# A change to a kernel

A Trainium2 kernel in raw Bass. Each change is traced through the code before it is run; then its result is given, and at the end why.

## The inputs

From the reference program:

~~~python
kernel_name = 'mk_decoder_postln_d1_seqx_r4_4de6a4'
~~~

The reference program's inputs, by name, type and shape:

~~~text
x: float32 [4, 512, 512]
itok_BxS_13_99985: int32 [4, 512]
ctx_2048: float32 [4, 512, 512]
L0_attn_Wq: float32 [512, 512]
L0_attn_Wk: float32 [512, 512]
L0_attn_Wv: float32 [512, 512]
L0_attn_Wo: float32 [512, 512]
L0_attn_Wg1: float32 [512, 32]
L0_attn_Wg2: float32 [32, 512]
L0_attn_norm_weight: float32 [512]
L0_ffn_gate_weight: float32 [128, 512]
L0_ffn_gate_up_proj: float32 [48, 384, 512]
L0_ffn_down_proj: float32 [48, 512, 192]
L0_ffn_old_to_new: int32 [128]
~~~

## The kernel

This version passes the check below. Parts that the changes do not touch are left out, as marked.

~~~python
from contextlib import ExitStack
import numpy as np
import concourse.bass as bass
from concourse import mybir
F32 = mybir.dt.float32
F32R = mybir.dt.float32r
BF16 = mybir.dt.bfloat16
F16 = mybir.dt.float16
I32 = mybir.dt.int32
U32 = mybir.dt.uint32
ALU = mybir.AluOpType
ACT = mybir.ActivationFunctionType
AX = mybir.AxisListType
P = 128
D = 512
KC = D // P
NB, SEQ = 4, 512
CH = SEQ // P
TOK = NB * SEQ
NT = TOK // P
H, HD = 16, 32
# ... lines 22 to 24 left out
LN_EPS, RMS_EPS = 1e-5, 1e-6
E1 = 4
VOCAB = 25000
PER = VOCAB // E1
SLOT_T = NT + E1 - 1
SLOTS = SLOT_T * P
OLD, E2, TOPK = 128, 48, 8
HALF_D = D // 2
FI = 192
CAP = 192
HALF = CAP // 2
# ... lines 36 to 44 stand in the diff
TAKEN = -3e38
ATTN_PACK = [("eye", P, (P,)), ("cos", P, (CH, HD)), ("sin", P, (CH, HD)), ("dk", P, (H,)), ("lam", P, (G,)), ("nw", P, (KC,)),
             ("dq", P, (G, P)), ("block", P, (P,)), ("wg1", P, (KC, RANK))]
SORT_PACK = [("before", P, (P,)), ("ids", P, (NT,)), ("tile_no", P, (SLOT_T,)), ("n_iota", P, (E2,)),
             ("ab_iota", P, (NA + NBB,)), ("place_no", GE * NA, (NBB,)), ("diag8", GE * NA, (GE,))]
def pack_rows(arrays, parts):
    out = np.zeros((P, sum(int(np.prod(shape)) for _, _, shape in parts)), np.float32)
    at = 0
    for name, rows, shape in parts:
        n = int(np.prod(shape))
        out[0:rows, at:at + n] = arrays.pop(name).reshape(rows, n)
        at += n
    return out
def shape_constants():
# ... lines 59 to 74 left out
    c = {
# ... lines 76 to 79 left out
        "tile_no": np.broadcast_to(np.arange(SLOT_T), (P, SLOT_T)),
# ... lines 81 to 86 left out
    c["spare"] = (TOK + i[:, None] + P * (np.arange(SLOT_T)[None, :] % 2)).astype(np.int32)
    return c
def build(nc, d):
    with ExitStack() as ctx:
        def sb(name, shape, dt=F32):
            return ctx.enter_context(nc.sbuf_tensor(name, shape, dt))
        def sem(name):
            return ctx.enter_context(nc.semaphore(name))
        def sem2(name):
            return [sem(name + "_even"), sem(name + "_odd")]
# ... lines 97 to 109 left out
        def whole(t):
            return t[(slice(None),) * len(t.shape)]
        arena = sb("arena", [P, ARENA])
        cut = [0]
        def take(name, shape, dt=F32):
            words = int(np.prod(shape[1:])) * mybir.dt.size(dt) // 4
            at, cut[0] = cut[0], cut[0] + (words + 7) // 8 * 8
            assert cut[0] <= ARENA, (name, cut[0])
# ... lines 118 to 124 left out
        x1_d = nc.dram_tensor("x1_rows", (TOK + SPARE, D), F32, kind="Internal").ap()
        x2_d = nc.dram_tensor("x2_rows", (TOK + SPARE, ROW), F32, kind="Internal").ap()
        y_d = nc.dram_tensor("y_rows", (TOK + SPARE, D), F32, kind="Internal").ap()
# ... lines 128 to 130 left out
        before, ids, tile_no, n_iota, ab_iota, place_no, diag8 = unpack("sort_pack", SORT_PACK)
        raw = sb("raw", [P, 4, KC, D])
        w_hi = sb("w_hi", [P, 4, KC, D], F32R)
        w_lo = sb("w_lo", [P, 4, KC, D], F32R)
# ... lines 135 to 140 left out
        zero = sb("zero", [P, D])
        minus_half = sb("minus_half", [P, H])
# ... lines 143 to 182 left out
        dest_i = sb("dest_i", [P, NT], U32)
        ids_i = sb("ids_i", [P, NT], I32)
        spare_i = sb("spare_i", [P, SLOT_T], I32)
        name_to = sb("name_to", [P, 1], U32)
        name_of = sb("name_of", [P, 1], I32)
        eid_f = sb("eid_f", [P, SLOT_T])
        eid_i = sb("eid_i", [P, SLOT_T], I32)
        cut[0] = 0
        slot_token = sb("slot_token", [P, SLOT_T], I32)
        idx_g = sb("idx_g", [P, 2], I32)
        idx_s = sb("idx_s", [P, 2], I32)
# ... lines 194 to 199 left out
        x2o = take("x2o", [P, 4, ROW])
# ... lines 201 to 225 left out
        place = take("place", [P, NT, E2])
# ... lines 227 to 243 left out
        ha_hi, ha_lo, hc, hc_hi = by_parity(x_hi), by_parity(x_lo), by_parity(o_hi), by_parity(o_lo)
        place_token = take("place_token", [HALF, E2, 2], I32)
        cidx_g = take("cidx_g", [HALF, 2, 2], I32)
        cidx_s = take("cidx_s", [HALF, 2, 2], I32)
        xg = take("xg", [HALF, 2, 2, ROW])
        xgT = take("xgT", [P, 2, KC, CAP])
        w_col = take("w_col", [HALF, 2, 2])
        sig_a = take("sig_a", [P, CAP]); sig_c = take("sig_c", [P, CAP])
        g_a = take("g_a", [P, CAP]); g_c = take("g_c", [P, CAP])
        h_a = take("h_a", [P, 2, CAP])
        h_c = take("h_c", [P, 2, CAP])
# ... lines 255 to 261 stand in the diff
        PQ, PK, PV, PT, PS0, PO, PM = 0, 1, 2, 3, 4, 6, 7
        attn_in = sem("attn_in"); late_in = sem("late_in"); sort_in = sem("sort_in"); gate_in = sem("gate_in"); ctx_in = sem("ctx_in"); wqk_in = sem("wqk_in"); wv_in = sem("wv_in"); wo_in = sem("wo_in")
        w_high = sem("w_high"); w_split = sem("w_split"); x_high = sem("x_high"); x_split = sem("x_split")
        o_high = sem("o_high")
        xT_in = sem2("xT_in")
        x_in = sem2("x_in")
        setup = sem("setup"); zeroed = sem("zeroed"); sort_v = sem("sort_v"); sort_p = sem("sort_p")
        slot_sorted = sem("slot_sorted"); slots_cleared = sem("slots_cleared"); slots_named = sem("slots_named"); name_set = sem("name_set")
        rows_cleared = sem("rows_cleared")
        v_made = sem("v_made"); q_made = sem("q_made"); k_made = sem("k_made")
        v_copied = sem("v_copied"); q_sig = sem("q_sig"); k_sig = sem("k_sig")
# ... lines 273 to 284 left out
        ve_made = sem("ve_made"); rstd_made = sem("rstd_made"); x1_made = sem("x1_made"); x1_kept = sem2("x1_kept")
        slot_token_in = sem("slot_token_in"); idx_g_set = sem("idx_g_set"); idx_s_set = sem("idx_s_set"); x1_got = sem2("x1_got")
        xg1_turned = sem("xg1_turned"); xg1_copied = sem("xg1_copied"); s_made = sem("s_made"); s_sig = sem("s_sig")
        s_silu = sem("s_silu"); h1_made = sem("h1_made"); h1_turned = sem("h1_turned"); h1_copied = sem("h1_copied")
        y1_made = sem("y1_made"); r2_made = sem("r2_made")
        x2_made = sem("x2_made")
        x2_turned = sem("x2_turned"); x2T_copied = sem("x2T_copied"); lg_made = sem("lg_made")
        router_v = sem("router_v"); rstep = sem("weights_v"); w_inverted = sem("w_inverted"); es_made = sem("es_made"); routed = sem("routed"); x2_kept = sem2("x2_kept")
        pick_v = sem("pick_v"); wo_scaled = sem("wo_scaled")
        wnat_in = sem("wnat_in"); tab_v = sem("tab_v"); pos_made = sem("pos_made"); hot_made = sem("hot_made")
        tab_made = sem("tab_made"); tab_cut = sem("tab_cut"); places_kept = sem("places_kept")
        c_half = sem("c_half"); tstep = sem("place_v"); hot_parts = sem("hot_parts")
        tab_masked = sem("tab_masked"); tab_step = sem("tab_step"); passed = sem("passed")
# ... lines 298 to 305 stand in the diff
                step(0, c, c == 0, False)
            with eng.Fori(0, NB - 1) as i:
                for c in range(2, CH):
                    step(i, c, False, False)
                for c in range(2):
                    step(i + 1, c, False, False)
            for c in range(2, CH):
                step(NB - 1, c, False, c == CH - 1)
        def split_ahead(b, c):
            return not (isinstance(b, int) and b == NB - 1 and c >= 2)
        def next_of(b, c):
# ... lines 317 to 319 left out
        def at_least(eng, s, n):
            if not (isinstance(n, int) and n <= 0):
                eng.wait_ge(s, n)
        def settle(eng):
            eng.sem_inc(passed, 1)
# ... lines 325 to 328 left out
        def slot_tiles(eng, step):
            for n in range(5):
                step(n, n % 2, n // 2, 2, n % 4)
            with eng.Fori(0, (SLOT_T - 7) // 4) as i:
                for m in range(5, 9):
                    step(4 * i + m, m % 2, 2 * i + m // 2, 2, m % 4)
            for n in range(SLOT_T - 2, SLOT_T):
                step(n, n % 2, n // 2, SLOT_T - 1 - n, n % 4)
        def experts(eng, step, between=None):
            for n in range(3):
                step(n, n % 2, n // 2, 2)
            with eng.Fori(0, NG - 1) as g:
# ... lines 341 to 352 left out
        def _(sp):
            sp.dma_start(whole(packs["sort_pack"]), d["sort_pack"]).then_inc(sort_in, 16)
# ... lines 355 to 359 left out
            sp.dma_start(whole(packs["attn_pack"]), d["attn_pack"]).then_inc(attn_in, 16)
# ... lines 361 to 365 left out
            sp.dma_start(whole(decay), d["decay"]).then_inc(late_in, 16)
# ... lines 367 to 372 left out
            def spare_rows():
                for k in range(2):
                    r = TOK + k * P
                    sp.dma_start(x1_d[r:r + P, :], zero[:, :]).then_inc(x1_kept[k], 16)
                    sp.dma_start(x2_d[r:r + P, 0:D], zero[:, :]).then_inc(rows_cleared, 16)
                    sp.dma_start(x2_d[r:r + P, D:ROW], zero[:, 0:E2]).then_inc(rows_cleared, 16)
                    sp.dma_start(y_d[r:r + P, :], zero[:, :]).then_inc(rows_cleared, 16)
            def store_x1(b, c):
                t = 4 * b + c
                sp.wait_ge(x1_made, t + 1)
                sp.dma_start(x1_d[bass.ds(P * t, P), :], x1o[:, c % 2, :]).then_inc(x1_kept[c % 2], 16)
            def a_tile(b, c, first, last):
                t = 4 * b + c
                if not first and not last:
# ... lines 387 to 393 stand in the diff
                    sp.dma_start(whole(raw), d["ctxw"]).then_inc(ctx_in, 16)
                if not (isinstance(t, int) and t < 2):
                    store_x1(*last_of(*last_of(b, c)))
                    sp.dma_start(x_res[:, c % 2, :], d["x"][bass.ds(P * t, P), :]).then_inc(x_in[c % 2], 16)
            tiles_of_a(sp, a_tile)
            sp.wait_ge(slots_named, 16 * NT)
            sp.dma_start(slot_token[:, :], token_of_slot_d.rearrange("(p j) a -> p (j a)", p=P)).then_inc(slot_token_in, 16)
            store_x1(NB - 1, CH - 2)
            store_x1(NB - 1, CH - 1)
            def load_up(n, p, k):
                at_least(sp, gu_made[p], k)
                sp.dma_start(wgu[p], d["gu"][bass.ds(n, 1)].rearrange("a p k o -> (a p) k o")).then_inc(gu_in[p], 16)
            def load_down(n, p, k):
                at_least(sp, dn_split[p], k)
                sp.dma_start(wdn[p][:, 0, :], d["dn"][bass.ds(n, 1), 0:P, :].rearrange("a p h -> (a p) h")).then_inc(dn_in[p], 16)
                sp.dma_start(wdn[p][P // 2:P, 1, :], d["dn"][bass.ds(n, 1), P:FI, :].rearrange("a p h -> (a p) h")).then_inc(dn_in[p], 16)
# ... lines 410 to 419 left out
            sp.wait_ge(x2_kept[0], 16 * (SLOT_T - SLOT_T // 2))
            sp.wait_ge(x2_kept[1], 16 * (SLOT_T // 2))
            sp.dma_start(whole(wnat), x2_d[0:TOK, D:ROW].rearrange("(j p) n -> p j n", p=P)).then_inc(wnat_in, 16)
            def keep_places(g):
                rows = token_of_place_d[bass.ds(g * GE * CAP, GE * CAP), :]
                sp.wait_ge(tab_cut, g + 1)
                sp.dma_start(rows.rearrange("(r b) a -> r (b a)", b=NBB), tab_i[:, :]).then_inc(places_kept, 16)
                sp.wait_ge(places_kept, 16 * (g + 1))
                sp.dma_start(place_token[:, bass.ds(g * GE, GE), :], rows.rearrange("(n p h) a -> p n (h a)", n=GE, h=2))\
                  .then_inc(place_token_in, 16)
# ... lines 430 to 448 stand in the diff
                for i, (lhs, rhs) in enumerate(((a_hi, b_hi), (a_hi, b_lo), (a_lo, b_hi))):
                    if low and i == 2:
                        pe.wait_ge(*low)
                    for k in range(KC):
                        m = pe.matmul(out, lhs[:, k, :], rhs[:, k, :], start=(i == 0 and k == 0), stop=(i == 2 and k == KC - 1))
                        if between:
                            between(i * KC + k)
                return m
            def project(n, bank, made, done, b, c):
                t = 4 * b + c
                pe.wait_ge(x_split, t + 1)
                at_least(pe, done, t)
                three_passes(ps[:, bank, :], x_hi, x_lo, w_hi[:, n], w_lo[:, n]).then_inc(made, 1)
# ... lines 462 to 482 left out
            def project_o(b, c, now, cuts, between=None):
# ... lines 484 to 489 left out
                three_passes(ps[:, PM, :], o_hi, o_lo, w_hi[:, 3], w_lo[:, 3], between=between).then_inc(wo_made, 1)
# ... lines 491 to 574 left out
            def expert_of(j):
                return pe.value_load(eid_i[0:1, bass.ds(j, 1)], min_val=0, max_val=E1 - 1)
            def expert_part(w, e):
                return w[:, bass.ds(e, 1), :, :].rearrange("p a k n -> p (a k) n")
            def turn_x(p, k, place):
                pe.wait_ge(x1_got[p], 16 * (k + 1))
                at_least(pe, xg1_copied, 2 * k + p)
                for q in range(KC):
                    m = pe.transpose(ps[:, BT, q * P:(q + 1) * P], x1g[:, place, q * P:(q + 1) * P], eye[:, :])
                m.then_inc(xg1_turned, 1)
            def up(j, p, k):
# ... lines 586 to 588 left out
                for half in range(2):
                    cols = slice(half * HALF_D, (half + 1) * HALF_D)
                    three_passes(ps[:, BS + half, 0:HALF_D], x_hi, x_lo, expert_part(w_hi, e)[:, :, cols], expert_part(w_lo, e)[:, :, cols],
# ... lines 592 to 599 left out
            def turn_x2(p, k, place):
                pe.wait_ge(x2_made, 2 * k + p + 1)
                at_least(pe, x2T_copied, 2 * k + p)
                for q in range(KC):
                    m = pe.transpose(ps[:, BX, q * P:(q + 1) * P], x2o[:, place, q * P:(q + 1) * P], eye[:, :])
# ... lines 605 to 611 left out
            def b_tile(j, p, k, left, place):
# ... lines 613 to 616 left out
                if left:
                    turn_x(*after_it(p, k), (place + 1) % 4)
                turn_h(p, k, 1)
                if not is_first(j):
                    turn_x2(*before_it(p, k), (place - 1) % 4)
                pe.wait_ge(o_high, NT + 2 * k + p + 1)
                at_least(pe, r2_made, 2 * k + p)
                three_passes(ps[:, BY, :], o_hi, o_lo, expert_part(w_hi, e), expert_part(w_lo, e),
# ... lines 625 to 634 left out
            route((SLOT_T - 2) % 2, (SLOT_T - 2) // 2)
            turn_x2((SLOT_T - 1) % 2, (SLOT_T - 1) // 2, (SLOT_T - 1) % 4)
            route((SLOT_T - 1) % 2, (SLOT_T - 1) // 2)
            pe.wait_ge(tab_v, 2)
            pe.wait_ge(c_half, 2)
            for half in range(2):
                js = slice(half * NT // 2, (half + 1) * NT // 2)
                out = ps[:, half, 0:NT // 2 * E2]
                pe.matmul(out, before_b[:, :], sel[:, js, :].rearrange("p j n -> p (j n)"), start=True, stop=False)
                pe.matmul(out, ones_b[:, :], sel_so_far[:, :, js].rearrange("p n j -> p j n"),
# ... lines 645 to 675 left out
            def c_down(p, k):
                pe.wait_ge(dn_split[p], k + 1)
                pe.wait_ge(h_split, 2 * k + p + 1)
                at_least(pe, y_scaled[1 - p], 2 * (k + p))
                for h in range(2):
                    cols = slice(h * HALF, (h + 1) * HALF)
# ... lines 682 to 686 left out
                m.then_inc(dn_made[p], 1)
# ... lines 688 to 698 left out
        def _(act):
# ... lines 700 to 711 left out
            def a_tile(b, c, first, last):
# ... lines 713 to 715 left out
                for j in range(HG):
                    rows = slice(j * HD, (j + 1) * HD)
# ... lines 718 to 724 left out
                act.activation(whole(kT), ps[:, PT, :].rearrange("p (g t) -> p g t", g=G), ACT.Copy).then_inc(kT_copied, 1)
# ... lines 726 to 730 left out
                if not first:
                    act.wait_ge(o_turned, t)
                    at_least(act, wo_made, t - 1)
                    act.activation(whole(o_hi), ps[:, PT, :].rearrange("p (k t) -> p k t", k=KC), ACT.Copy).then_inc(o_high, 1)
# ... lines 735 to 745 left out
            def high_x(b, c):
# ... lines 747 to 749 left out
                act.activation(whole(x_hi), xT[:, c % 2], ACT.Copy).then_inc(x_high, 1)
# ... lines 751 to 755 left out
            act.activation(warm[:, :], minus_half[:, :], ACT.Sigmoid)
# ... lines 757 to 772 left out
            act.activation(whole(o_hi), ps[:, PT, :].rearrange("p (k t) -> p k t", k=KC), ACT.Copy).then_inc(o_high, 1)
# ... lines 774 to 776 left out
            def high_x1(p, k):
                act.wait_ge(xg1_turned, 2 * k + p + 1)
                at_least(act, s_made, 2 * (2 * k + p))
                act.activation(whole(x_hi).rearrange("p k t -> p (k t)"), ps[:, BT, :], ACT.Copy).then_inc(x_high, 1)
            def front(p, k):
                at_least(act, s_silu, 2 * (2 * k + p))
                for half in range(2):
                    cols = slice(half * HALF_D, (half + 1) * HALF_D)
                    act.wait_ge(s_made, 2 * (2 * k + p) + half + 1)
                    act.activation(sig_s[:, cols], ps[:, BS + half, 0:HALF_D], ACT.Sigmoid).then_inc(s_sig, 1)
            def copy_x2(p, k):
                act.wait_ge(x2_turned, 2 * k + p + 1)
                act.activation(whole(x2T).rearrange("p k t -> p (k t)"), ps[:, BX, :], ACT.Copy).then_inc(x2T_copied, 1)
# ... lines 790 to 792 left out
            def b_tile(j, p, k, left, place):
                act.wait_ge(h1_turned, 2 * k + p + 1)
                at_least(act, y1_made, 2 * k + p)
                act.activation(whole(o_hi).rearrange("p k t -> p (k t)"), ps[:, BH, :], ACT.Copy).then_inc(o_high, 1)
# ... lines 797 to 807 left out
            exps((SLOT_T - 2) % 2, (SLOT_T - 2) // 2)
            copy_x2((SLOT_T - 1) % 2, (SLOT_T - 1) // 2)
            exps((SLOT_T - 1) % 2, (SLOT_T - 1) // 2)
# ... lines 811 to 815 left out
            def scale_y(p, k):
                act.wait_ge(dn_made[p], k + 1)
                act.wait_ge(w_copied[p], k + 1)
                at_least(act, y_added[p], 32 * k)
                act.activation(ye[:, p, 0, :], ps[0:HALF, CY, :], ACT.Copy, scale=w_col[:, p, 0:1]).then_inc(y_scaled[p], 1)
            def c_expert(n, p, k, left):
# ... lines 822 to 828 left out
                if not first:
                    scale_y(1 - p, k - (1 - p))
                act.wait_ge(dn_in[p], 32 * (k + 1))
                at_least(act, dn_made[p], k)
                act.activation(wdn_hi[p][:, 0, :], wdn[p][:, 0, :], ACT.Copy)
                act.activation(wdn_hi[p][0:P // 2, 1, :], wdn[p][P // 2:P, 1, :], ACT.Copy)
                act.activation(wdn_hi[p][P // 2:P, 1, :], wdn[p][P // 2:P, 1, :], ACT.Copy).then_inc(dn_high, 1)
                act.wait_ge(h_made, 2 * (2 * k + p + 1))
                act.activation(ha_hi[:, p, :], h_a[:, p, :], ACT.Copy)
                act.activation(hc[0:P // 2, p, :], h_c[P // 2:P, p, :], ACT.Copy)
                act.activation(hc_hi[P // 2:P, p, :], h_c[P // 2:P, p, :], ACT.Copy).then_inc(h_high, 1)
# ... lines 840 to 855 stand in the diff
            dve.memset(zero[:, :], 0.0).then_inc(zeroed, 1)
            dve.wait_ge(sort_in, 32)
            dve.tensor_copy(tok_f[:, :], tok_i[:, :]).then_inc(sort_v, 1)
            dve.wait_ge(sort_v, 1)
            for e in range(E1 - 1):
                m = dve.tensor_scalar(ge[:, e, :], tok_f[:, :], float(PER * (e + 1)), None, ALU.is_ge)
            m.then_inc(sort_v, 1)
            dve.wait_ge(sort_v, 2)
            dve.tensor_scalar(onehot[:, 0, :], ge[:, 0, :], -1.0, 1.0, ALU.mult, ALU.add)
            dve.tensor_tensor(onehot[:, 1:E1 - 1, :], ge[:, 0:E1 - 2, :], ge[:, 1:E1 - 1, :], ALU.subtract)
            dve.tensor_copy(onehot[:, E1 - 1, :], ge[:, E1 - 2, :]).then_inc(sort_v, 1)
            dve.wait_ge(sort_p, 1)
            dve.tensor_copy(whole(total).rearrange("p e j -> p (e j)"), ps[:, PO, 64:64 + E1 * NT]).then_inc(sort_v, 1)
            dve.tensor_copy(whole(rank).rearrange("p e j -> p (e j)"), ps[:, PO, 0:E1 * NT]).then_inc(sort_v, 1)
            dve.wait_ge(sort_v, 5)
            for e in range(E1):
                m = dve.tensor_tensor_scan(cum[:, e, :], ones[:, 0:NT], total[:, e, :], 0.0, ALU.mult, ALU.add)
# ... lines 873 to 877 left out
            dve.tensor_tensor(whole(rank), whole(rank), whole(cum), ALU.add).then_inc(sort_v, 1)
            dve.wait_ge(sort_v, 8)
            dve.tensor_reduce(tiles[:, :], whole(lot), AX.X, ALU.add).then_inc(sort_v, 1)
            dve.tensor_tensor(whole(rank), whole(rank), whole(total), ALU.subtract).then_inc(sort_v, 1)
            dve.wait_ge(sort_v, 10)
            dve.tensor_tensor_scan(tiles_cum[:, :], ones[:, 0:E1], tiles[:, :], 0.0, ALU.mult, ALU.add).then_inc(sort_v, 1)
# ... lines 884 to 888 left out
            for e in range(1, E1 - 1):
                dve.wait_ge(sort_v, 13 + (e > 1))
                dve.scalar_tensor_tensor(eid_f[:, :], tile_no[:, :], tiles_cum[:, e:e + 1], eid_f[:, :], ALU.is_ge, ALU.add)\
# ... lines 892 to 894 left out
            for e in range(E1):
                m = dve.scalar_tensor_tensor(rank[:, e, :], rank[:, e, :], start[:, e:e + 1], onehot[:, e, :], ALU.add, ALU.mult)
            m.then_inc(sort_v, 1)
            dve.wait_ge(sort_v, 17)
            dve.tensor_reduce(dest[:, :], whole(rank).rearrange("p e j -> p j e"), AX.X, ALU.add).then_inc(sort_v, 1)
# ... lines 900 to 905 left out
            dve.scalar_tensor_tensor(dest_i[:, :], row_i[:, :], float(SLOT_T), slot_i[:, :], ALU.mult, ALU.add).then_inc(sort_v, 1)
# ... lines 907 to 912 left out
            def keep_router():
                dve.wait_ge(sort_p, 2)
                dve.tensor_copy(whole(router).rearrange("p k n -> p (k n)"), ps[:, PS0, 0:KC * E2]).then_inc(pick_v, 1)
                dve.tensor_scalar(kept_bias[:, :], ps[:, PS0, KC * E2:(KC + 1) * E2], -1.0, -NEG, ALU.add, ALU.mult).then_inc(pick_v, 1)
# ... lines 917 to 931 left out
            def rotated_sum(b, c, which):
# ... lines 933 to 941 left out
                dve.tensor_tensor(out[:, :], r1_[:, :], r2_[:, :], ALU.add).then_inc(done, 1)
# ... lines 943 to 948 left out
            def copy_o(b, c):
                t = 4 * b + c
                dve.wait_ge(o_high, t + 1)
                dve.tensor_tensor(whole(o_lo), ps[:, PT, :].rearrange("p (k t) -> p k t", k=KC), whole(o_hi).bitcast(F32),
                                  ALU.subtract).then_inc(oT_copied, 1)
            def layer_norm1(b, c):
# ... lines 955 to 958 left out
                dve.tensor_tensor(r1[:, :], ps[:, PM, :], x_res[:, c % 2, :], ALU.add).then_inc(r1_made, 1)
# ... lines 960 to 962 left out
                at_least(dve, rstd_made, t)
                settle(dve)
                dve.bn_aggr(mv1[:, :], stat1[:, :]).then_inc(mv_made, 1)
            def finish_x1(b, c):
                t = 4 * b + c
                dve.wait_ge(rstd_made, t + 1)
                dve.wait_ge(x1_kept[c % 2], 16 * (2 * b + c // 2 + 1))
                dve.tensor_scalar(x1o[:, c % 2, :], r1[:, :], mv1[:, 0:1], rstd1[:, 0:1], ALU.subtract, ALU.mult).then_inc(x1_made, 1)
            def a_tile(b, c, first, last):
# ... lines 972 to 974 left out
                dve.tensor_tensor(whole(q_decT), ps[:, PT, :].rearrange("p (g t) -> p g t", g=G), dq, ALU.mult)\
# ... lines 976 to 986 left out
                if c < CH - 1:
# ... lines 988 to 990 left out
                    dve.tensor_tensor(whole(state_add), ps[:, PM, :].rearrange("p (g t) -> p g t", g=G),
# ... lines 992 to 994 left out
                    if c:
                        dve.wait_ge(st_decayed, 2 * b + c)
                        dve.tensor_tensor(state[:, c % 2], whole(state_add), whole(state_dec), ALU.add).then_inc(st_new, 1)
                    else:
                        dve.tensor_copy(state[:, c % 2], whole(state_add)).then_inc(st_new, 1)
# ... lines 1000 to 1022 left out
                dve.tensor_reduce(ms[:, :], squares[:, :].rearrange("p (h i) -> p h i", h=H), AX.X, ALU.add).then_inc(ms_made, 1)
            def low_x(b, c):
                t = 4 * b + c
                dve.wait_ge(x_high, t + 1)
                dve.tensor_tensor(whole(x_lo), xT[:, c % 2], whole(x_hi).bitcast(F32), ALU.subtract).then_inc(x_split, 1)
            def low_part(n):
                return dve.tensor_tensor(w_lo[:, n], raw[:, n], w_hi[:, n].bitcast(F32), ALU.subtract)
# ... lines 1030 to 1053 left out
            def hidden(p, k, half):
                n = 2 * (2 * k + p) + half
                cols = slice(half * HALF_D, (half + 1) * HALF_D)
# ... lines 1057 to 1061 left out
            def route(p, k):
# ... lines 1063 to 1065 left out
                dve.tensor_tensor(logits[:, :], ps[:, BL, 0:E2], kept_bias[:, :], ALU.add).then_inc(router_v, 1)
                dve.wait_ge(router_v, v0 + 1)
                settle(dve)
                dve.max(top8[:, :], logits[:, :]).then_inc(router_v, 1)
                dve.wait_ge(router_v, v0 + 2)
                settle(dve)
                dve.match_replace(marked[:, :], top8[:, :], logits[:, :], TAKEN).then_inc(router_v, 1)
                dve.tensor_scalar(neg_max[:, :], top8[:, 0:1], -1.0, None, ALU.mult).then_inc(router_v, 1)
            def low_h(p, k):
                dve.wait_ge(o_high, NT + 2 * k + p + 1)
                dve.tensor_tensor(whole(o_lo).rearrange("p k t -> p (k t)"), ps[:, BH, :],
                                  whole(o_hi).bitcast(F32).rearrange("p k t -> p (k t)"), ALU.subtract).then_inc(h1_copied, 1)
            def low_x1(p, k):
                dve.wait_ge(x_high, NT + 2 * k + p + 1)
                dve.tensor_tensor(whole(x_lo).rearrange("p k t -> p (k t)"), ps[:, BT, :],
                                  whole(x_hi).bitcast(F32).rearrange("p k t -> p (k t)"), ALU.subtract).then_inc(xg1_copied, 1)
            def route_weights(p, k, place):
# ... lines 1083 to 1085 left out
                dve.tensor_scalar(not_chosen[:, :], marked[:, :], TAKEN / 2, -1.0, ALU.is_le, ALU.add).then_inc(rstep, 1)
                dve.wait_ge(es_made, 2 * k + p + 1)
                r0 = 5 * j
                dve.tensor_scalar(es1[:, :], es[:, :], -1.0, 1.0, ALU.mult, ALU.add).then_inc(rstep, 1)
# ... lines 1090 to 1099 left out
                dve.scalar_tensor_tensor(x2o[:, place, D:ROW], chosen[:, :], w_inv[:, 0:1], not_chosen[:, :], ALU.mult, ALU.add)\
                   .then_inc(routed, 1)
            def b_tile(j, p, k, left, place):
# ... lines 1103 to 1107 left out
                if is_later(j):
                    route_weights(p, k - 1, (place - 2) % 4)
                dve.wait_ge(y1_made, 2 * k + p + 1)
                at_least(dve, x2_made, 2 * k + p)
                dve.tensor_tensor(r2[:, :], ps[:, BY, :], x1g[:, place, :], ALU.add).then_inc(r2_made, 1)
                dve.wait_ge(r2_made, 2 * k + p + 1)
                dve.bn_stats(stat2[:, :], r2[:, :]).then_inc(stat_made, 1)
                dve.wait_ge(stat_made, NT + 2 * k + p + 1)
                settle(dve)
                dve.bn_aggr(mv2[:, :], stat2[:, :]).then_inc(mv_made, 1)
                if left:
                    hidden(*after_it(p, k), 0)
# ... lines 1120 to 1125 stand in the diff
            hidden(0, 0, 1)
            slot_tiles(dve, b_tile)
            for j in (SLOT_T - 2, SLOT_T - 1):
                route(j % 2, j // 2)
                route_weights(j % 2, j // 2, j % 4)
            def cut_table(g):
                dve.wait_ge(tab_made, g + 1)
                at_least(dve, tab_step, 2 * g)
                dve.tensor_tensor(whole(tab), ps[0:GE * NA, 6, 0:GE * NBB].rearrange("r (n b) -> r n b", n=GE),
                                  diag8[:, :].unsqueeze(2).to_broadcast([GE * NA, GE, NBB]), ALU.mult).then_inc(tab_masked, 1)
                dve.wait_ge(tab_masked, g + 1)
                at_least(dve, tab_cut, g)
                dve.tensor_reduce(tab_r[:, :], whole(tab).rearrange("r n b -> r b n"), AX.X, ALU.add).then_inc(tab_step, 1)
# ... lines 1139 to 1142 left out
                dve.scalar_tensor_tensor(tab_i[:, :], tab_r[:, :], float(TOK), tab_spare[:, :], ALU.add, ALU.add).then_inc(tab_cut, 1)
            dve.memset(before_b[:, :], 0.0).then_inc(c_half, 1)
            dve.wait_ge(c_half, 1)
            dve.tensor_scalar(before_b[:, :], before[:, :], -1.0, None, ALU.add)
# ... lines 1147 to 1149 left out
            dve.tensor_scalar(ids_h[:, :], ids[:, :], -float(TOK), None, ALU.add)
            dve.tensor_copy(ones_b[:, :], ones[:, :]).then_inc(c_half, 1)
            dve.wait_ge(wnat_in, 16)
            dve.tensor_scalar(whole(sel), whole(wnat), 0.0, None, ALU.is_ge)
            dve.tensor_scalar(sel_t[:, :, :], whole(wnat).rearrange("p j n -> p n j"), 0.0, None, ALU.is_ge).then_inc(tab_v, 1)
            dve.wait_ge(tab_v, 1)
            dve.tensor_tensor_scan(sel_so_far[:, :, :].rearrange("p n j -> p (n j)"), same_expert[:, :, :].rearrange("p n j -> p (n j)"),
                                   sel_t[:, :, :].rearrange("p n j -> p (n j)"), 0.0, ALU.mult, ALU.add).then_inc(tab_v, 1)
            def places(ns, done):
                for half in range(2):
                    js = slice(half * NT // 2, (half + 1) * NT // 2)
                    out = ps[:, half, 0:NT // 2 * E2].rearrange("p (j n) -> p j n", n=E2)[:, :, ns]
                    dve.wait_ge(pos_made, half + 1)
                    dve.scalar_tensor_tensor(ok[:, js, ns], out, float(CAP), sel[:, js, ns], ALU.is_lt, ALU.mult).then_inc(tstep, 1)
                    dve.wait_ge(tstep, done + 2 * half + 1)
                    dve.scalar_tensor_tensor(place[:, js, ns], out, 1.0, ok[:, js, ns], ALU.add, ALU.mult).then_inc(tstep, 1)
                dve.wait_ge(tstep, done + 4)
                dve.tensor_scalar(place_i[:, :, ns], place[:, :, ns], -1.0, None, ALU.add).then_inc(tstep, 1)
                dve.wait_ge(tstep, done + 5)
                dve.tensor_single_scalar(a_i[:, :, ns], place_i[:, :, ns], 4, ALU.arith_shift_right)
                dve.tensor_single_scalar(b_i[:, :, ns], place_i[:, :, ns], NBB - 1, ALU.bitwise_and).then_inc(tstep, 1)
                dve.wait_ge(tstep, done + 6)
# ... lines 1172 to 1177 stand in the diff
            dve.wait_ge(c_half, 2)
            def one_hots_b(g, halves=(0, 1)):
                at_least(dve, tab_made, g)
                for half in halves:
                    js = slice(half * NT // 2, (half + 1) * NT // 2)
                    shape = [P, NT // 2, GE, NBB]
                    dve.tensor_tensor(hot_b[:, js], b_h[:, js, bass.ds(g * GE, GE)].unsqueeze(3).to_broadcast(shape),
                                      ab_h[:, NA:NA + NBB].unsqueeze(1).unsqueeze(1).to_broadcast(shape), ALU.is_equal)
            def one_hots_a(g):
                shape = [P, NT, GE, NA]
                dve.tensor_tensor(whole(hot_a), a_h[:, :, bass.ds(g * GE, GE)].unsqueeze(3).to_broadcast(shape),
                                  ab_h[:, 0:NA].unsqueeze(1).unsqueeze(1).to_broadcast(shape), ALU.is_equal).then_inc(hot_parts, 1)
            def hot_ids(g):
                dve.wait_ge(hot_parts, g + 1)
                dve.tensor_tensor(whole(hot_id).rearrange("p j n a -> p j (n a)"), whole(hot_a).rearrange("p j n a -> p j (n a)"),
# ... lines 1193 to 1208 left out
            places(slice(GE, E2), 7)
# ... lines 1210 to 1212 left out
            LO, HI = slice(0, P // 2), slice(P // 2, P)
# ... lines 1214 to 1217 left out
            def keep_w(n, p, k):
                dve.wait_ge(c_turned[p], k + 1)
                at_least(dve, y_scaled[p], 2 * k)
                dve.tensor_copy(w_col[:, p, :], xg[:, p, :, bass.ds(n + D, 1)].rearrange("p h a -> p (h a)")).then_inc(w_copied[p], 1)
            def scale_y(p, k):
                dve.wait_ge(dn_made[p], k + 1)
                dve.wait_ge(w_copied[p], k + 1)
                at_least(dve, y_added[p], 32 * k)
                dve.tensor_scalar(ye[:, p, 1, :], ps[0:HALF, CY + 1, :], w_col[:, p, 1:2], None, ALU.mult).then_inc(y_scaled[p], 1)
            def c_expert(n, p, k, left):
# ... lines 1228 to 1233 left out
                at_least(dve, dn_made[p], k)
# ... lines 1235 to 1240 left out
                    scale_y(1 - p, k - (1 - p))
                if not last:
                    keep_w(n + 1, 1 - p, k + p)
                dve.wait_ge(dn_high, 2 * k + p + 1)
                dve.tensor_tensor(wdn_lo[p][:, 0, :], wdn[p][:, 0, :], wdn_hi[p][:, 0, :].bitcast(F32), ALU.subtract)
                dve.tensor_tensor(wdn_lo[p][LO, 1, :], wdn[p][HI, 1, :], wdn_hi[p][HI, 1, :].bitcast(F32), ALU.subtract)\
                   .then_inc(dn_split[p], 1)
                dve.wait_ge(h_high, 2 * k + p + 1)
                dve.tensor_tensor(ha_lo[:, p, :], h_a[:, p, :], ha_hi[:, p, :].bitcast(F32), ALU.subtract)
                dve.tensor_tensor(hc[HI, p, :], h_c[HI, p, :], hc_hi[HI, p, :].bitcast(F32), ALU.subtract).then_inc(h_split, 1)
            copy_x(0, 0)
# ... lines 1252 to 1271 stand in the diff
            pool.memset(whole(q_blocks), 0.0).then_inc(zeroed, 1)
            def cosines(b, c, which):
                t = 4 * b + c
                x, r1_, silu_, one = ((q_act, rot1_q, q_silu, q_r1), (k_act, rot1_k, k_silu, k_r1))[which]
                pool.wait_ge(silu_, t + 1)
                pool.tensor_tensor(r1_[:, :].rearrange("p (h i) -> p h i", h=H), x[:, :].rearrange("p (h i) -> p h i", h=H),
                                   cos[:, c, :].unsqueeze(1).to_broadcast([P, H, HD]), ALU.mult).then_inc(one, 1)
            def decay_k(b, c):
                pool.wait_ge(k_rotated, 4 * b + c + 1)
                at_least(pool, add_made, 3 * b + max(c - 1, 0))
                pool.tensor_tensor(k_dec[:, c % 2, :].rearrange("p (h i) -> p h i", h=H), k_rot[:, :].rearrange("p (h i) -> p h i", h=H),
                                   dk[:, :].unsqueeze(2).to_broadcast([P, H, HD]), ALU.mult).then_inc(k_decayed, 1)
            def rstd1_of(b, c):
                t = 4 * b + c
                pool.wait_ge(mv_made, t + 1)
                settle(pool)
                pool.tensor_scalar(ve1[:, :], mv1[:, 1:2], 1.0, LN_EPS, ALU.mult, ALU.add).then_inc(ve_made, 1)
                pool.wait_ge(ve_made, t + 1)
                at_least(pool, x1_made, t)
                pool.tensor_tensor(rstd1[:, :], ve1[:, :], minus_half[:, 0:1], ALU.pow).then_inc(rstd_made, 1)
            def name_slots(t):
                at_least(pool, slots_named, 16 * t)
                settle(pool)
                pool.tensor_copy(name_to[:, :], dest_i[:, bass.ds(t, 1)])
                pool.tensor_copy(name_of[:, :], ids_i[:, bass.ds(t, 1)]).then_inc(name_set, 1)
                pool.wait_ge(name_set, t + 1)
                settle(pool)
                pool.indirect_dma_start(out=token_of_slot_d, out_offset=bass.IndirectOffsetOnAxis(ap=name_to[:, :], axis=0),
                                        in_=name_of[:, :], in_offset=None).then_inc(slots_named, 16)
            def a_tile(b, c, first, last):
                t = 4 * b + c
                bn, cn = next_of(b, c)
                if 0 < c < CH - 1:
                    pool.wait_ge(st_new, 3 * b + c)
                    pool.tensor_tensor(whole(state_dec), state[:, (c - 1) % 2], lam[:, :].unsqueeze(2).to_broadcast([P, G, P]),
# ... lines 1307 to 1318 left out
                settle(pool)
                pool.tensor_scalar(ms_eps[:, :], ms[:, :], 1.0 / HD, RMS_EPS, ALU.mult, ALU.add).then_inc(ms_plus, 1)
                pool.wait_ge(ms_plus, t + 1)
                at_least(pool, o_normed, t)
                pool.tensor_tensor(rms_inv[:, :], ms_eps[:, :], minus_half[:, :], ALU.pow).then_inc(rms_made, 1)
# ... lines 1324 to 1331 left out
            name_slots(0)
            tiles_of_a(pool, a_tile)
            rstd1_of(NB - 1, CH - 1)
            def gather(j, p, k, place):
                at_least(pool, r2_made, 2 * k + p - 3)
                at_least(pool, x1_got[p], 16 * k)
                settle(pool)
                pool.tensor_copy(idx_g[:, p:p + 1], slot_token[:, bass.ds(j, 1)]).then_inc(idx_g_set, 1)
                pool.wait_ge(idx_g_set, 2 * k + p + 1)
                settle(pool)
                pool.indirect_dma_start(out=x1g[:, place, :], out_offset=None, in_=x1_d,
# ... lines 1343 to 1348 stand in the diff
                pool.wait_ge(routed, 2 * k + p + 1)
# ... lines 1350 to 1355 stand in the diff
                if is_later(j):
                    scatter(j - 2, p, k - 1, (place - 2) % 4)
                pool.wait_ge(mv_made, NT + 2 * k + p + 1)
                settle(pool)
                pool.tensor_scalar(ve2[:, :], mv2[:, 1:2], 1.0, LN_EPS, ALU.mult, ALU.add).then_inc(ve_made, 1)
                pool.wait_ge(ve_made, NT + 2 * k + p + 1)
                pool.tensor_tensor(rstd2[:, :], ve2[:, :], minus_half[:, 0:1], ALU.pow).then_inc(rstd_made, 1)
            pool.wait_ge(slot_token_in, 16)
            pool.wait_ge(rows_cleared, 3 * 16 * SPARE // P)
            pool.wait_ge(x1_kept[0], 16 * (NT // 2 + 1))
            pool.wait_ge(x1_kept[1], 16 * (NT // 2 + 1))
# ... lines 1367 to 1369 left out
            for j in (SLOT_T - 2, SLOT_T - 1):
                scatter(j, j % 2, j // 2, j % 4)
            def c_gather(n, p, k):
# ... lines 1373 to 1375 left out
                settle(pool)
                pool.tensor_copy(cidx_g[:, p, :], place_token[:, bass.ds(n, 1), :].rearrange("p a h -> p (a h)")).then_inc(cg_set, 1)
                pool.wait_ge(cg_set, 2 * k + p + 1)
                settle(pool)
                for h in range(2):
                    pool.indirect_dma_start(out=xg[:, p, h, :], out_offset=None, in_=x2_d,
                                            in_offset=bass.IndirectOffsetOnAxis(ap=cidx_g[:, p, h:h + 1].bitcast(U32), axis=0))\
                        .then_inc(got[p], 16)
            def c_scatter(n, p, k):
                at_least(pool, y_added[p], 32 * k)
                settle(pool)
                pool.tensor_copy(cidx_s[:, p, :], place_token[:, bass.ds(n, 1), :].rearrange("p a h -> p (a h)")).then_inc(cs_set, 1)
                pool.wait_ge(cs_set, 2 * k + p + 1)
                pool.wait_ge(y_scaled[p], 2 * (k + 1))
                at_least(pool, y_added[1 - p], 32 * (k + p))
                settle(pool)
                for h in range(2):
                    pool.indirect_dma_start(out=y_d, out_offset=bass.IndirectOffsetOnAxis(ap=cidx_s[:, p, h:h + 1].bitcast(U32), axis=0),
                                            in_=ye[:, p, h, :], in_offset=None, compute_op=ALU.add).then_inc(y_added[p], 16)
            def c_expert(n, p, k, left):
                if left == 2:
                    c_gather(n + 2, p, k + 1)
                if not is_first(n):
                    c_scatter(n - 1, *before_it(p, k))
            def between(g, m):
# ... lines 1401 to 1428 stand in the diff
    a = {k: np.asarray(v) for k, v in inputs.items()}
    x = a["x"].reshape(TOK, D)
    def rows(w):
        return w.reshape(KC, P, -1).transpose(1, 0, 2)
    gu = a["L0_ffn_gate_up_proj"]
    gu = np.concatenate([gu[:, 0:P], gu[:, FI:FI + P], gu[:, P:FI], gu[:, FI + P:]], 1)
    arrays = {
        "x": x,
        "xT": x.reshape(NT, P, KC, P).transpose(0, 3, 2, 1),
        "wqkv": np.stack([rows(a["L0_attn_W" + n]) for n in "qkv"], 1),
# ... lines 1439 to 1455 left out
    d["out"] = nc.dram_tensor("out", (TOK, D), F32, kind="ExternalOutput").ap()
# ... lines 1457 to 1459 left out
~~~

## The check

Each version is built for the chip and then run in the instruction-level simulator with its race detector on. The run must end, and the outputs must be finite and agree with the reference within bounds. A version can fail by a data race, a semaphore race, a deadlock, NaN or inf, wrong values, a read of memory that it has not written, or a refusal by the build. The simulator fills memory that was never written with NaN and refuses most reads of bytes that still belong to an earlier tile.

## Change 1, to the kernel above

~~~diff
--- before.py
+++ after.py
@@ -36,9 +36,9 @@
 NA, NBB = 12, 16
 GE = 8
 NG = E2 // GE
-PART = (NT - 1) // (NG - 1)
-assert PART * (NG - 1) == NT - 1
 ROW = D + E2
+LAST = 8
+LT = NT // LAST
 SPARE = 2 * P
 ARENA = 75 * 256
 NEG = -1e30
@@ -255,7 +255,6 @@
         ye = take("ye", [HALF, 2, 2, D])
         cut[0] = 0
         y_all = take("y_all", [P, NT, D])
-        x2_all = whole(w_lo).bitcast(F32).rearrange("p e k n -> p (e k) n")
         stat3 = sb("stat3", [P, NT, 6]); mv3 = sb("mv3", [P, NT, 2]); ve3 = sb("ve3", [P, NT]); rstd3 = sb("rstd3", [P, NT])
         shift3 = sb("shift3", [P, NT])
         ps = ctx.enter_context(nc.psum_tensor("ps", [P, 8, 512], F32))
@@ -298,8 +297,8 @@
         gu_in = sem2("gu_in"); dn_in = sem2("dn_in"); place_token_in = sem("place_token_in"); cg_set = sem("cg_set"); cs_set = sem("cs_set")
         got = sem2("got"); c_turned = sem2("c_turned"); c_copied = sem("c_copied"); w_copied = sem2("w_copied")
         gu_made = sem2("gu_made"); c_sig = sem("c_sig"); g_made = sem("g_made"); h_made = sem("h_made")
-        dn_made = sem2("dn_made"); dn_split = sem2("dn_split"); dn_high = sem("dn_high"); h_high = sem("h_high"); h_split = sem("h_split"); y_scaled = sem2("y_scaled"); y_added = sem2("y_added"); y_cleared = sem("y_cleared")
-        y_in = sem2("y_in"); x2_in = sem("x2_in"); shift_made = sem("shift_made"); r3_too = sem("r3_too"); r3_made = sem("r3_made")
+        dn_made = sem2("dn_made"); dn_split = sem2("dn_split"); dn_high = sem("dn_high"); h_high = sem("h_high"); h_split = sem("h_split"); y_scaled = sem2("y_scaled"); y_added = sem2("y_added"); y_seeded = sem2("y_seeded")
+        y_in = [sem("y_in_" + str(q)) for q in range(4)]; shift_made = sem("shift_made")
         out_made = sem("out_made"); out_kept = sem("out_kept")
         def tiles_of_a(eng, step):
             for c in range(2):
@@ -387,7 +386,6 @@
                     bn, cn = next_of(b, c)
                     sp.wait_ge(g1_made, t)
                     sp.dma_start(xT[:, cn % 2], d["xT"][bass.ds(t + 1, 1)].rearrange("a p k t -> (a p) k t")).then_inc(xT_in[cn % 2], 16)
-                sp.dma_start(y_d[bass.ds(P * t, P), :], zero[:, :]).then_inc(y_cleared, 16)
                 if isinstance(t, int) and t == 1:
                     spare_rows()
                     sp.wait_ge(w_split, 4)
@@ -430,19 +428,20 @@
             def between(g, m):
                 if m == 2:
                     keep_places(g + 1)
-                if m == 5:
-                    js = bass.ds(PART * g, PART)
-                    sp.dma_start(x2_all[:, js, :], x2_d[bass.ds(PART * P * g, PART * P), 0:D].rearrange("(j p) n -> p j n", p=P))\
-                      .then_inc(x2_in, 16)
             keep_places(0)
-            sp.dma_start(x2_all[:, NT - 1, :], x2_d[(NT - 1) * P:TOK, 0:D]).then_inc(x2_in, 16)
             experts(sp, load_expert, between)
             for p in range(2):
                 sp.wait_ge(y_added[p], 32 * (E2 // 2))
-            for q in range(4):
-                at_least(sp, y_in[q % 2], 16 * (q // 2))
-                sp.dma_start(y_all[:, 4 * q:4 * q + 4, :], y_d[4 * q * P:4 * (q + 1) * P, :].rearrange("(j p) n -> p j n", p=P))\
-                  .then_inc(y_in[q % 2], 16)
+            for q in range(LAST):
+                at_least(sp, y_in[q % 4], 16 * (q // 4))
+                sp.dma_start(y_all[:, LT * q:LT * (q + 1), :], y_d[LT * q * P:LT * (q + 1) * P, :].rearrange("(j p) n -> p j n", p=P))\
+                  .then_inc(y_in[q % 4], 16)
+            for q in range(LAST):
+                js = slice(LT * q, LT * (q + 1))
+                sp.wait_ge(out_made, q + 1)
+                sp.dma_start(d["out"][LT * q * P:LT * (q + 1) * P, :].rearrange("(j p) n -> p j n", p=P), y_all[:, js, :])\
+                  .then_inc(out_kept, 16)
+            sp.wait_ge(out_kept, 16 * LAST)
         @block.tensor
         def _(pe):
             def three_passes(out, a_hi, a_lo, b_hi, b_lo, low=None, between=None):
@@ -840,16 +839,11 @@
             copy_x(0, 0)
             experts(act, c_expert)
             scale_y(1, E2 // 2 - 1)
-            for q in range(4):
-                act.wait_ge(shift_made, 2 * q + 2)
-                for j in range(4 * q, 4 * q + 4):
+            for q in range(LAST):
+                act.wait_ge(shift_made, q + 1)
+                for j in range(LT * q, LT * (q + 1)):
                     m = act.activation(y_all[:, j, :], y_all[:, j, :], ACT.Identity, bias=shift3[:, j:j + 1], scale=rstd3[:, j:j + 1])
-                    if j % 2:
-                        m.then_inc(out_made, 1)
-                        act.wait_ge(out_made, (j + 1) // 2)
-                        act.dma_start(d["out"][(j - 1) * P:(j + 1) * P, :].rearrange("(j p) n -> p j n", p=P), y_all[:, j - 1:j + 1, :])\
-                           .then_inc(out_kept, 16)
-            act.wait_ge(out_kept, 16 * NT // 2)
+                m.then_inc(out_made, 1)
         @block.vector
         def _(dve):
             dve.memset(ones[:, :], 1.0).then_inc(setup, 1)
@@ -1120,6 +1114,7 @@
                     hidden(*after_it(p, k), 1)
                 dve.wait_ge(rstd_made, NT + 2 * k + p + 1)
                 at_least(dve, x2_kept[p], 16 * (k - 1))
+                at_least(dve, y_seeded[p], 16 * (k - 1))
                 dve.tensor_scalar(x2o[:, place, 0:D], r2[:, :], mv2[:, 0:1], rstd2[:, 0:1], ALU.subtract, ALU.mult).then_inc(x2_made, 1)
             low_x1(0, 0)
             hidden(0, 0, 0)
@@ -1172,6 +1167,8 @@
                 dve.tensor_copy(a_h[:, :, ns], a_i[:, :, ns])
                 dve.tensor_copy(b_h[:, :, ns], b_i[:, :, ns]).then_inc(tstep, 1)
                 dve.wait_ge(tstep, done + 7)
+            dve.wait_ge(y_seeded[0], 16 * (SLOT_T - SLOT_T // 2))
+            dve.wait_ge(y_seeded[1], 16 * (SLOT_T // 2))
             dve.memset(a_h[:, :, E2:], 0.0)
             dve.memset(b_h[:, :, E2:], 0.0)
             places(slice(0, GE), 0)
@@ -1252,20 +1249,22 @@
             keep_w(0, 0, 0)
             experts(dve, c_expert, between)
             scale_y(1, E2 // 2 - 1)
-            dve.wait_ge(x2_in, 16 * NG)
-            for q in range(4):
-                js = slice(4 * q, 4 * q + 4)
-                dve.wait_ge(y_in[q % 2], 16 * (q // 2 + 1))
-                dve.tensor_tensor(y_all[:, 4 * q:4 * q + 3, :], y_all[:, 4 * q:4 * q + 3, :], x2_all[:, 4 * q:4 * q + 3, :], ALU.add).then_inc(r3_made, 1)
-                dve.wait_ge(r3_made, q + 1)
-                dve.wait_ge(r3_too, q + 1)
-                for j in range(4 * q, 4 * q + 4):
+            def shift_of(q):
+                js = slice(LT * q, LT * (q + 1))
+                dve.wait_ge(rstd_made, NT + SLOT_T + q + 1)
+                dve.scalar_tensor_tensor(shift3[:, js], mv3[:, js, 0], -1.0, rstd3[:, js], ALU.mult, ALU.mult).then_inc(shift_made, 1)
+            for q in range(LAST):
+                dve.wait_ge(y_in[q % 4], 16 * (q // 4 + 1))
+                for j in range(LT * q, LT * (q + 1)):
                     m = dve.bn_stats(stat3[:, j, :], y_all[:, j, :])
                 m.then_inc(stat_made, 1)
                 dve.wait_ge(stat_made, NT + SLOT_T + q + 1)
-                for j in range(4 * q, 4 * q + 4):
+                for j in range(LT * q, LT * (q + 1)):
                     m = dve.bn_aggr(mv3[:, j, :], stat3[:, j, :])
                 m.then_inc(mv_made, 1)
+                if q:
+                    shift_of(q - 1)
+            shift_of(LAST - 1)
         @block.gpsimd
         def _(pool):
             pool.memset(minus_half[:, :], -0.5).then_inc(setup, 1)
@@ -1343,6 +1342,7 @@
                                         in_offset=bass.IndirectOffsetOnAxis(ap=idx_g[:, p:p + 1].bitcast(U32), axis=0)).then_inc(x1_got[p], 16)
             def scatter(j, p, k, place):
                 at_least(pool, x2_kept[p], 16 * k)
+                at_least(pool, y_seeded[p], 16 * k)
                 settle(pool)
                 pool.tensor_copy(idx_s[:, p:p + 1], slot_token[:, bass.ds(j, 1)]).then_inc(idx_s_set, 1)
                 pool.wait_ge(idx_s_set, 2 * k + p + 1)
@@ -1350,6 +1350,8 @@
                 settle(pool)
                 pool.indirect_dma_start(out=x2_d, out_offset=bass.IndirectOffsetOnAxis(ap=idx_s[:, p:p + 1].bitcast(U32), axis=0),
                                         in_=x2o[:, place, :], in_offset=None).then_inc(x2_kept[p], 16)
+                pool.indirect_dma_start(out=y_d, out_offset=bass.IndirectOffsetOnAxis(ap=idx_s[:, p:p + 1].bitcast(U32), axis=0),
+                                        in_=x2o[:, place, 0:D], in_offset=None).then_inc(y_seeded[p], 16)
             def b_tile(j, p, k, left, place):
                 if left == 2:
                     gather(j + 2, p, k + 1, (place + 2) % 4)
@@ -1401,28 +1403,19 @@
                 if m == 3:
                     pool.wait_ge(place_token_in, 16 * (g + 2))
             pool.wait_ge(place_token_in, 16)
-            pool.wait_ge(y_cleared, 16 * NT)
+            pool.wait_ge(y_seeded[0], 16 * (SLOT_T - SLOT_T // 2))
+            pool.wait_ge(y_seeded[1], 16 * (SLOT_T // 2))
             c_gather(0, 0, 0)
             c_gather(1, 1, 0)
             experts(pool, c_expert, between)
             c_scatter(E2 - 1, 1, E2 // 2 - 1)
-            def last_sum(q):
-                pool.wait_ge(y_in[q % 2], 16 * (q // 2 + 1))
-                pool.tensor_tensor(y_all[:, 4 * q + 3, :], y_all[:, 4 * q + 3, :], x2_all[:, 4 * q + 3, :], ALU.add).then_inc(r3_too, 1)
-            pool.wait_ge(x2_in, 16 * NG)
-            last_sum(0)
-            for q in range(4):
-                js = slice(4 * q, 4 * q + 4)
-                if q < 3:
-                    last_sum(q + 1)
+            for q in range(LAST):
+                js = slice(LT * q, LT * (q + 1))
                 pool.wait_ge(mv_made, NT + SLOT_T + q + 1)
+                settle(pool)
                 pool.tensor_scalar(ve3[:, js], mv3[:, js, 1], 1.0, LN_EPS, ALU.mult, ALU.add).then_inc(ve_made, 1)
                 pool.wait_ge(ve_made, NT + SLOT_T + q + 1)
-                pool.tensor_tensor(rstd3[:, js], ve3[:, js], minus_half[:, 0:4], ALU.pow).then_inc(rstd_made, 1)
-                pool.wait_ge(rstd_made, NT + SLOT_T + q + 1)
-                pool.tensor_tensor(shift3[:, js], mv3[:, js, 0], rstd3[:, js], ALU.mult).then_inc(shift_made, 1)
-                pool.wait_ge(shift_made, 2 * q + 1)
-                pool.tensor_scalar(shift3[:, js], shift3[:, js], -1.0, None, ALU.mult).then_inc(shift_made, 1)
+                pool.tensor_tensor(rstd3[:, js], ve3[:, js], minus_half[:, 0:LT], ALU.pow).then_inc(rstd_made, 1)
 def kernel(**inputs):
     import concourse.bacc as bacc
     from concourse.bass_utils import run_bass_kernel_spmd as run
~~~

### Trace

1. The hunks, in order.
 - `PART` and its assert go; `LAST = 8`, `LT = NT // LAST` = 16 // 8 = 2.
 - `x2_all`, a view of `w_lo`, goes.
 - Semaphores: `y_cleared`, `x2_in`, `r3_too`, `r3_made` and the two `y_in` go; two `y_seeded` and four `y_in` come.
 - SP: the zeroing of `y_d` token rows and the `x2_all` loads go; eight two-tile `y_all` loads and eight stores to `out` come.
 - ACT: only the final affine stays, one `out_made` per pair of tiles.
 - DVE: a `y_seeded` wait before `x2o` is rewritten, two waits before the `a_h` memset, a new tail with `shift_of`.
 - Pool: each scatter also writes `y_d`; the wait before phase C changes; the tail computes only `ve3` and `rstd3`.

2. Semaphore budget. Removed: 1 + 1 + 1 + 1 + 2 = 6. Added: 2 + 4 = 6. The total is unchanged. No printed line still names a removed semaphore, `PART` or `x2_all`; lines left out may, and cannot be checked.

3. Is every `y_d` row that the output reads written? Before, `y_d` was zeroed and x2 added later. Now `scatter` writes `x2o[:, place, 0:D]` to rows `idx_s`. The same indices fill `x2_d[0:TOK]`, which is read through `wnat` and the gathers, so they cover every token. Unused slots hold `c["spare"]` = TOK + i + P·(tile % 2): rows distinct inside one DMA. The Trainium skill on DMA requires unique indices within one scatter; 128 partitions give 128 different spare rows, and a token has one slot.

4. Spare rows across tiles. Tiles 0 and 2 share spare rows TOK..TOK+127. The second tile's scatter first passes `at_least(pool, y_seeded[p], 16 * k)`: p = 0, k = 1 waits for 16, the full count of tile 0's seed. Tile 1 uses the other 128 rows. The earlier zeros from `spare_rows` number 2 × 3 DMAs under `rows_cleared`, so 96; Pool waits for 3·16·256 // 128 = 96 before its tile loop. The spare rows are ordered.

5. `idx_s` reuse. Both DMAs of a scatter read `idx_s[:, p:p+1]`. The next copy into that column follows both `x2_kept[p] >= 16k` and `y_seeded[p] >= 16k`. Counts for p = 0 run k = 0..9, and for p = 1 k = 0..8. At most one seed per parity is in flight, so 16k can be met only by seeds 0..k-1. No ambiguous wait arises.

6. `x2o` reuse. Tile j uses place j % 4, last used by tile j − 4, which is k − 2 of that parity. DVE waits for 16·(k − 1), all seeds through k − 2. For j = 4: k = 2, wait 16, tile 0's seed. For j = 18: k = 9, wait 128, eight even seeds, through tile 14. Does this deadlock? Pool issues `scatter(j - 2)` in `b_tile(j)`, so tile 14's scatter is in Pool's tile 16, before DVE's tile 18. Pool's wait inside that scatter concerns tile 12, issued at tile 14. No cycle.

7. Are the seeded values ready? `scatter` waits `routed`, incremented by DVE after it has written D:ROW; the 0:D part came earlier on the same queue, carrying `x2_made`. The source now has 512 of 560 columns per row, matching `y_d` rows of 512. A plain indirect DMA from Pool, legal in the same form as its neighbour.

8. Arena reuse after phase B. The added DMA keeps reading `x2o` after `x2_kept` is complete. Which arena tensors cover it? SP's `wnat` load waits only for `x2_kept` 160 and 144, and DVE writes `sel`, `sel_t` and `sel_so_far` after `wnat_in`, all before the new `y_seeded` waits. Does one overlap `x2o`? Their `take` lines are left out, so the offsets cannot be formed. `before_b` and `ones_b` are written with no wait for the final `x2_kept` counts, so the old kernel already needed them apart from `x2o`. The new waits for 16·10 = 160 and 16·9 = 144 sit directly before `dve.memset(a_h...)`, covering `a_h`, `b_h`, `place` and the hot tensors. `place_token` and the later phase C buffers follow `tab_cut` or Pool's own waits. This remains an open risk for `wnat` and the `sel` group only.

9. Accumulation into `y_d`. Pool waits for the same 160 and 144 before `c_gather(0, 0, 0)`, hence before any `c_scatter`. The skill's DMA page warns that a plain write beside an accumulate on the same bytes may be lost; here all seeds have reached full count. Each `c_scatter` still waits for the other parity's `y_added`. The sum is x2 plus the experts' terms, so the later add of x2 is rightly absent.

10. SP tail. After both `y_added` reach 32·24 = 768, q = 0 loads tiles 0–1 under `y_in[0]`; q = 3 tiles 6–7 under `y_in[3]`; q = 4 first waits `y_in[0] >= 16`; q = 7 loads 14–15 after `y_in[3] >= 16`. DVE waits 16 for q < 4 and 32 after. One DMA in flight per semaphore, so no mixed counts. The footprint of `y_all` and the wait before its first load are unchanged.

11. DVE tail. q = 0: `bn_stats` on tiles 0, 1, `stat_made` 16 + 19 + 1 = 36, `bn_aggr`, `mv_made` 36. q = 1 does tiles 2, 3, then `shift_of(0)` waits `rstd_made` 36. Pool reaches 36 from `mv_made` 36 alone. q = 7 ends with `shift_of(6)` at 42, then `shift_of(7)` at 43. No circular wait. The `mv3` reads are ordered through `mv_made` to Pool's `rstd_made`.

12. Arithmetic. `(mv3 * -1.0) * rstd3` is −mean·rstd, shape [128, 2] on both inputs, SBUF, partition 0: legal on DVE. ACT gives rstd·y − mean·rstd, the layer norm. Pool's `minus_half[:, 0:LT]` is [128, 2], matching `ve3[:, js]`, which nothing rewrites.

13. ACT and stores. ACT waits `shift_made >= q + 1`; DVE increments it once per q, so 8 in all. That wait also covers DVE's reads of `y_all`. Only the second activation increments `out_made`, and ACT is strict FIFO by the skill's PSUM page. SP waits q + 1, stores rows 256q to 256q + 255, and ends at `out_kept` 128 = 16 × 8. SP is past its loads by then, and none depends on a store. The added `settle(pool)` sits between a wait and a tensor op and waits for nothing printed.

14. Weighing. No fault is certain. The riskiest new access is the seed DMA's read of `x2o` into `y_d`; it is closed by `at_least(dve, y_seeded[p], 16 * (k - 1))` in phase B and by the two waits before the `a_h` memset. The residual doubt is a race through `wnat` or `sel` in unseen arena offsets. The forecast is that the check passes.

Verdict before the run: it passes the check (chance of passing: 82 in 100).

### Result

The version passed the check.

## Why change 1 passed

A near version failed with a data race:

~~~text
RaceCondition: Single-core race (core 0)
WRITE(arena) without proper synchronization with prior op READ(arena) that updates y_seeded_even to 160, but this WRITE only waited on y_seeded_even >= 144. The prior op is SDMA packets on SWDGE queue 0 (qPoolDynamic) engines 0,1,2,3,4,5,6,7,8,9,10,11,12,13,14,15 (#72 on engine 0).
Prior Instruction I-8139 :  PL DMACopy out=[dt.float32@y_rows_set:[[512, 2304], [1, 512]]] in=[dt.float32@arena_set+5248:[[19200, 128], [1, 512]], dt.uint32@idx_s_set:[[2, 128], [1, 1]], R[Pool_last_index_8137]] queue=qPoolDynamic mode=Copy oob_is_err=True cce_op=AluOpType.bypass single_packet=False ant_dge_precooked=False  update:S[y_seeded_even]+=16
[cut]
~~~

From that version to this one:

~~~diff
--- before.py
+++ after.py
@@ -1168,4 +1168,6 @@
                 dve.tensor_copy(b_h[:, :, ns], b_i[:, :, ns]).then_inc(tstep, 1)
                 dve.wait_ge(tstep, done + 7)
+            dve.wait_ge(y_seeded[0], 16 * (SLOT_T - SLOT_T // 2))
+            dve.wait_ge(y_seeded[1], 16 * (SLOT_T // 2))
             dve.memset(a_h[:, :, E2:], 0.0)
             dve.memset(b_h[:, :, E2:], 0.0)
~~~

The weak point is the second DMA that `scatter` now issues. It reads `x2o[:, place, 0:D]`, an arena tensor, and reports only on `y_seeded`, so the full `x2_kept` count no longer means that `x2o` is free. The last even scatter, tile 18, waits for `16 * k` with k = 9, that is 144, and then adds the tenth increment. Anything ordered behind its issue alone, with no later wait on `y_seeded`, such as DVE past `wnat_in`, knows of 144 only.

The message shows this: the `y_rows` DMA that updates `y_seeded_even` to 160 still reads the arena while a write has waited only for 144. The write itself is cut. It is likely a DVE write from the `a_h` memset onward, since waits added there clear the report.

The lines that differ are `dve.wait_ge(y_seeded[0], 16 * (SLOT_T - SLOT_T // 2))` and its odd twin. SLOT_T is 19, so they ask for 160 and 144, every seed. In the kernel before the change only the `x2_d` scatter read `x2o` this late; SP's `wnat` load waits for all of `x2_kept`, and DVE waits for `wnat_in`.

The rule, from the message and the DMA page: a DMA's completion says nothing of a DMA issued after it; here the full count of the later DMA's own semaphore, `y_seeded`, shows its source free.

On a chip. No chip run of this version is shown, and a pass in the simulator leaves that open.

The trace in hindsight. The forecast was right. Step 8 decided it: it asked what overlays `x2o` once `x2_kept` is complete and named the two waits before the `a_h` memset, the lines the near version lacks. Step 5's trip counts and step 6's wait of 128 at j = 18 recount correctly; the message's 144 fits Pool's own wait in tile 18's scatter. Step 8 left open whether `wnat` or `sel` overlaps `x2o`, since their `take` lines are left out; the pass settles that for the race detector. Step 2 leaned on unseen lines for leftover uses of removed names, and the successful build settles it.

To carry over. When a second DMA with its own semaphore is added on an existing source buffer, check that every later overlay of bytes that it reads is ordered after those reads, here by waits for the new semaphore's final count, not merely for the old one or the count before the last transfer.
